# A change to a kernel

A Trainium2 kernel in raw Bass for eight cores. Each change is traced through the code before it is run; then its result is given, and at the end why.

## The inputs

The reference program's inputs, by name, type and shape, before any split over the cores:

~~~text
x: float32 [128, 32, 512]
itok_B_0_15: int32 [128]
itok_B_0_2: int32 [128]
L0_cond_weights: float32 [16, 32, 32]
L0_attn_w_qkv: float32 [6144, 512]
L0_attn_w_dense: float32 [512, 4096]
L0_cond2_W: float32 [512, 512]
L0_cond2_lora_A: float32 [5, 512, 32]
L0_cond2_lora_B_w: float32 [512, 32]
L0_ffn_qweight: int32 [512, 512]
L0_ffn_scale: float32 []
L0_ffn_zero_point: float32 []
L0_ffn_bias: float32 [512]
~~~

## The kernel

This version passes the check below. Parts that the changes do not touch are left out, as marked.

~~~python
from contextlib import ExitStack
import numpy as np
import concourse.bass as bass
from concourse import mybir
from concourse.alu_op_type import AluOpType as ALU
CORES = 8
P = 128
def build_program(nc, shapes):
    f32, f16, i32 = mybir.dt.float32, mybir.dt.float16, mybir.dt.int32
    ACT = mybir.ActivationFunctionType
    AX = mybir.AxisListType
    B, S, E, NCOND, NLAB, R, KV, G = shapes
    D = P
    TB = P // S
    TOK = B * S
    NT = TOK // P
    NC = E // P
    WT = G + 2 + NC
    VT, KT, QT, DT = 0, 1, 2, 2 + G
    PAIRS = WT // 2
    QKV_PAIRS = DT // 2
    GROUP = 6
    PROJ = G + 2
    NJ = 4
    SPLIT = 2.0 ** 15
# ... lines 26 to 33 left out
    cond_rows = ext("cond_rows", [P, NT + 1], i32)
    label_rows = ext("label_rows", [P, NT], i32)
    w_cond = ext("w_cond", [NCOND, S, S])
    w_base = ext("w_base", [P, NC, E])
    q_ffn = ext("q_ffn", [P, NC, E], i32)
# ... lines 39 to 46 left out
    with ctx:
# ... lines 48 to 72 left out
        rows = sb("rows", [P, NT], i32)
        cond = sb("cond", [P, NT + 1], i32)
        label = sb("label", [P, NT], i32)
# ... lines 76 to 94 left out
        ident = sb("ident", [P, P])
# ... lines 96 to 99 left out
        gall = [sb(f"gall{m}", [P, P * GROUP]) for m in range(2)]
        wsc = [sb(f"wsc{j}", [P, 13]) for j in range(KV + 1)]
        wts = [sb(f"wts{j}", [P, 3]) for j in range(KV + 1)]
        fsum = sb("fsum", [P, 22])
        turn_in = [sb(f"turn_in{m}", [P, P]) for m in range(4)]
        turn_max = [sb(f"turn_max{m}", [P, 1]) for m in range(4)]
        turn_diag = [sb(f"turn_diag{m}", [P, 8]) for m in range(4)]
        ones = sb("ones", [P, P])
        xsc = sb("xsc", [P, 12])
        pP = [pb(f"pP{m}") for m in range(2)]
        pA = [pb(f"pA{m}") for m in range(2)]
        pD = [pb(f"pD{m}") for m in range(2)]
        pS = pb("pS")
        pT = pb("pT")
        pT16 = pT[:, :].bitcast(f16)
        pC = [*pP, pT, pS]
        pM = [*pA, *pD]
        pE = [pS, *pA, pT]
        pY = [*pP, *pA]
        pL = [pS, pD[1]]
        pTurn = [pT, pS, pS, pT]
        names = """wcond_in fsc_in label_in idx_in la_in lb_in bias_in xt_in out_done
# ... lines 122 to 128 stand in the diff
            x2_max x2_scaled x_hi x_lo xb_ready low_done low_sel low_full low_hi low_lo low_t lowt_copied
            y_done ot_ready""".split()
        s = {n: ctx.enter_context(nc.semaphore(n)) for n in names}
        gath_in = [ctx.enter_context(nc.semaphore(f"gath_in{n}")) for n in range(NT)]
        x_in = [ctx.enter_context(nc.semaphore(f"x_in{n}")) for n in range(2)]
        quant_in = [ctx.enter_context(nc.semaphore(f"quant_in{c}")) for c in range(NC)]
        base_in = [ctx.enter_context(nc.semaphore(f"base_in{c}")) for c in range(NC)]
        w_first = [ctx.enter_context(nc.semaphore(f"w_first{k}")) for k in range(QKV_PAIRS)]
        wq_in = [ctx.enter_context(nc.semaphore(f"wq_in{m}")) for m in range(3)]
        wd_in = [ctx.enter_context(nc.semaphore(f"wd_in{m}")) for m in range(3)]
        IDENT_TURN = 2
        WARM = 9
        out_parts = [(c, slice(0, TOK)) for c in range(NC - 1)] + [
            (NC - 1, slice(0, TOK // 2)), (NC - 1, slice(TOK // 2, TOK))]
        def pair32(i, k):
            if k < QKV_PAIRS:
# ... lines 145 to 148 left out
        def pair_scale(i, k):
            if k < QKV_PAIRS:
                return wts[i][:, min(k, 1):min(k, 1) + 1]
            return wts[i + 1][:, 2:3]
        def high_of_pair(i, k):
            if k >= QKV_PAIRS:
                return s["wd_hi"], i * (PAIRS - QKV_PAIRS) + k - QKV_PAIRS + 1
            return (s["w0_hi"], k + 1) if i == 0 else (s["wq_hi"], (i - 1) * QKV_PAIRS + k + 1)
        def scaled_pair(i, k):
            if k >= QKV_PAIRS:
                return s["wd_scaled"], i * (PAIRS - QKV_PAIRS) + k - QKV_PAIRS + 1
            return s["wq_scaled"], (i - 1) * QKV_PAIRS + k + 1
        def low_of_pair(i, k):
            if k >= QKV_PAIRS:
# ... lines 163 to 169 stand in the diff
        def pDense(i, c):
            return pP[3 - c] if i == KV - 2 and c >= 2 else pD[c % 2]
        turned_bank = pS[:, :].rearrange("p (b t) -> p b t", b=B)
        def chunked(ap):
            return ap.rearrange("p (c d) -> p c d", c=NC)
        block = ctx.enter_context(nc.Block())
        @block.sync
        def _(sp):
            def load_qkv(i):
                if i == 2:
                    sp.wait_ge(s["xmax_ready"], 2)
                    sp.wait_ge(s["c_done"], NT)
                if i >= 3:
                    sp.wait_ge(*low_of_pair(i - 3, QKV_PAIRS - 1))
                sp.dma_start(WQ[i % 3][:, :, :], weights[i, :, 0:DT, :]).then_inc(wq_in[i % 3], 16)
            def load_dense(i):
                if i >= 3:
                    sp.wait_ge(*low_of_pair(i - 3, PAIRS - 1))
                sp.dma_start(WD[i % 3][:, :, :], weights[i, :, DT:WT, :]).then_inc(wd_in[i % 3], 16)
            def load_fold(c):
                sp.dma_start(FQ[:, c, :].bitcast(i32), q_ffn[:, c, :]).then_inc(quant_in[c], 16)
# ... lines 191 to 193 left out
            def group_rows_out(j):
                sp.wait_ge(s["group_max"], group_parts(j))
                sp.dma_start(group_rows[j], gmax[j % 2][:, :]).then_inc(s["group_out"], 16)
            def group_rows_in(j):
                sp.wait_ge(s["group_out"], 16 * j)
                if j >= 3:
                    sp.wait_ge(s["wscale_ready"], j)
                sp.dma_start(gall[j % 2][:, :], group_rows[j].rearrange("p c -> (p c)").unsqueeze(0).to_broadcast(
                    [P, P * GROUP])).then_inc(s["group_in"], 16)
# ... lines 203 to 248 left out
        def _(pool):
# ... lines 250 to 261 left out
            turn(pool.memset(ident[:, :], 0.0))
            turn(pool.affine_select(out=ident[:, :], in_=ident[:, :], compare_op=ALU.not_equal, fill=1.0, base=0,
                                    pattern=[[-1, P]], channel_multiplier=1))
            assert turns[0] == IDENT_TURN
            pool.memset(ones[:, :], 1.0).then_inc(s["ones_ready"], 1)
# ... lines 267 to 278 left out
            for i in range(KV):
                if i + 1 < KV:
                    for k in range(QKV_PAIRS):
                        weight_low(i + 1, k)
                for k in range(QKV_PAIRS, PAIRS):
                    weight_low(i, k)
            pool.wait_ge(s["bias_in"], 16)
            for c in range(NC):
                pool.wait_ge(s["x2_done"], KV * NC - NC + c + 1)
                pool.tensor_scalar(XB[:, c, :], X2[:, c, :], bias[:, c:c + 1], None, ALU.add).then_inc(s["xb_ready"], 1)
        @block.scalar
        def _(act):
            act.dma_start(cond[:, :], cond_rows).then_inc(s["idx_in"], 16)
            act.dma_start(fsc[:, :], ffn_affine.to_broadcast([P, 2])).then_inc(s["fsc_in"], 16)
# ... lines 293 to 300 stand in the diff
                    act.wait_ge(s["p_done"], (i - 1) * PROJ)
                if i >= 2 and k == QKV_PAIRS:
                    act.wait_ge(s["d_done"], (i - 1) * NC)
                act.activation(pair16(i, k, 0), pair32(i, k), ACT.Copy, scale=pair_scale(i, k)
                               ).then_inc(high_of_pair(i, k)[0], 1)
                if i > 0 or k >= QKV_PAIRS:
                    act.activation(pair32(i, k), pair32(i, k), ACT.Copy, scale=pair_scale(i, k)
                                   ).then_inc(scaled_pair(i, k)[0], 1)
            def projected(i, t):
                n = i * PROJ + t
                act.wait_ge(s["p_done"], n + 1)
                src = pP[t % 2][:, :]
                if t == VT:
                    dst, src = VHL[i % 2][:, 0, :, :], src.rearrange("p (n d) -> p n d", n=NT)
# ... lines 315 to 322 left out
            def exponentials(i):
                act.wait_ge(s["s_sub"], i + 1)
                act.activation(turned_bank, S2[:, :, :], ACT.Exp, scale=wsc[i][:, 11:12]).then_inc(s["exp_done"], 1)
# ... lines 326 to 345 left out
            act.activation(ident16[:, :], ident[:, :], ACT.Copy).then_inc(s["ident16_ready"], 1)
            act.wait_ge(s["bd_clear"], 1)
            for h in range(2):
# ... lines 349 to 351 left out
                for a in range(TB):
# ... lines 353 to 361 left out
            weight_high(0, 0)
# ... lines 363 to 365 left out
            for t in range(PROJ):
                projected(0, t)
                if t == KT:
                    weight_high(0, 1)
                    weight_high(0, 2)
                    folded()
                if t == QT + 2:
                    weight_high(1, 0)
            weight_high(1, 1)
            weight_high(1, 2)
            folded_rows()
            exponentials(0)
            projected(1, VT)
            for i in range(1, KV):
                more = i + 1 < KV
                if i > 1:
                    projected(i, VT)
                projected(i, KT)
                if i == 1:
                    probabilities_high(0)
                if i == KV - 1:
                    folded_high(0)
# ... lines 388 to 400 stand in the diff
                    for j in range(TB):
                        attended(i - 1, j)
                if more and i > 2:
                    weight_high(i + 1, 0)
                projected(i, QT + 2)
                if i == 1:
                    weight_high(0, QKV_PAIRS + 1)
                if more and i > 2:
                    weight_high(i + 1, 1)
                if not more:
                    weight_high(i, QKV_PAIRS)
                projected(i, QT + 3)
                if not more:
                    weight_high(i, QKV_PAIRS + 1)
                if i <= 2:
                    weight_high(i + 1, 0)
                    weight_high(i + 1, 1)
# ... lines 418 to 426 stand in the diff
            for j in range(TB):
                attended(end, j)
            act.wait_ge(s["x2_scaled"], 1)
            for c in range(NC):
                act.wait_ge(s["x2_done"], end * NC + c + 1)
                act.activation(XHL[:, 0, c, :], X2[:, c, :], ACT.Copy, scale=xsc[:, 8:9]).then_inc(s["x_hi"], 1)
            act.wait_ge(s["low_full"], 1)
            act.activation(LOWS[:, :, 0::2, :], LOWF[:, :, :].unsqueeze(2).to_broadcast([P, NT, 2, R]),
                           ACT.Copy).then_inc(s["low_hi"], 1)
            act.wait_ge(s["low_t"], 1)
            act.activation(LOWT[:, :], pT16[:, 0:TOK], ACT.Copy).then_inc(s["lowt_copied"], 1)
        @block.vector
        def _(dve):
            links = [0]
            def chained(instructions):
                for ins in instructions:
                    links[0] += 1
                    ins.then_inc(s["chain"], 1)
                    dve.wait_ge(s["chain"], links[0])
            def powers(src, power, inverse):
                yield dve.tensor_scalar(power, src, 1e-30, 2.0, ALU.max, ALU.mult)
                yield dve.tensor_scalar(power.bitcast(i32), power.bitcast(i32), 0x7F800000, None, ALU.bitwise_and)
                yield dve.tensor_scalar(inverse.bitcast(i32), power.bitcast(i32), -1.0, float(254 << 23),
                                        ALU.mult, ALU.add)
            def absmax(dst, src):
                return dve.tensor_reduce(dst, src, AX.X, ALU.max, apply_absolute_value=True)
            def flat(ap):
                return ap.rearrange("p a b -> p (a b)")
            for m in range(2):
                dve.memset(gmax[m][:, :], 0.0).then_inc(s["clear_done"], 1)
            for m in range(4):
                dve.memset(turn_in[m][:, :], 0.0).then_inc(s["clear_done"], 1)
            dve.wait_ge(s["clear_done"], 6)
            dve.wait_ge(s["idx_in"], 16)
            dve.tensor_scalar(rows[:, :], cond[:, 0:NT], float(S), cond[:, NT:NT + 1], ALU.mult, ALU.add).then_inc(s["rows_ready"], 1)
            def dequantize(c):
                if c == 0:
                    dve.wait_ge(s["fsc_in"], 16)
# ... lines 465 to 473 stand in the diff
                if i == 0 and k < QKV_PAIRS:
                    dve.wait_ge(w_first[k], 16)
                elif k < QKV_PAIRS:
                    dve.wait_ge(wq_in[i % 3], 16 * ((i + 2) // 3))
                else:
                    dve.wait_ge(wd_in[i % 3], 16 * (i // 3 + 1))
                return absmax(dst, flat(pair32(i, k)))
            def group_max(i, k):
                j = i if k < QKV_PAIRS else i + 1
                column = 0 if k == 0 else k + 1
                if j >= 3 and k == (0 if j < KV else QKV_PAIRS):
                    dve.wait_ge(s["group_out"], 16 * (j - 2))
                pair_max(i, k, gmax[j % 2][:, column:column + 1]).then_inc(s["group_max"], 1)
            for c in range(2):
                dequantize(c)
            half = NT // 2
            dve.wait_ge(s["wcond_in"], 16)
            absmax(turn_in[0][:, 1:2], wcond[:, :]).then_inc(s["turn_ready"], 1)
            for n in range(2):
                dve.wait_ge(x_in[n], 16)
                absmax(xmaxs[:, n:n + 1], flat(XN[:, n * half:(n + 1) * half, :])).then_inc(s["xmax_ready"], 1)
            pair_max(0, 0, turn_in[0][:, 2:3]).then_inc(s["turn_ready"], 1)
            dve.wait_ge(s["xmax_ready"], 2)
            dve.tensor_reduce(turn_in[0][:, 0:1], xmaxs[:, 0:2], AX.X, ALU.max).then_inc(s["turn_ready"], 1)
            def scores_scales(j):
                sc = wsc[j]
# ... lines 500 to 516 stand in the diff
                    dense_scale.then_inc(s["chain"], 1)
                    links[0] += 1
                    scores_scales(j)
                else:
                    chained([dense_scale])
            def low(dst, src, high, done, scale=EVAC):
                dve.scalar_tensor_tensor(dst, src, scale, high, ALU.mult, ALU.subtract).then_inc(s[done], 1)
            def projected(i, t):
                dve.wait_ge(s["p_hi"], i * PROJ + t + 1)
                src = pP[t % 2][:, :]
                if t == VT:
                    low(VHL[i % 2][:, 1, :, :], src.rearrange("p (n d) -> p n d", n=NT), VHL[i % 2][:, 0, :, :], "p_lo")
                    return
                hl = [KHL[:, h, :, :] if t == KT else QHL[:, h, :, t - QT, :] for h in range(2)]
                low(hl[1], src.rearrange("p (b t) -> p b t", b=B), hl[0], "p_lo")
            def attended(i, j):
                dve.wait_ge(s["a_hi"], i * TB + j + 1)
                low(attention(i)[:, 1, :, j * P:(j + 1) * P], pE[j][:, :].rearrange("p (g t) -> p g t", g=G),
                    attention(i)[:, 0, :, j * P:(j + 1) * P], "a_lo", 1.0)
            def update(i, c):
# ... lines 537 to 539 left out
                dve.scalar_tensor_tensor(X2[:, c, :], pDense(i, c)[:, :], wsc[i + 1][:, 12:13], X2[:, c, :],
                                         ALU.mult, ALU.add).then_inc(s["x2_done"], 1)
            def spread(row):
                return row[:, :].unsqueeze(2).to_broadcast([P, B, S])
            def scores(i):
# ... lines 545 to 547 left out
                dve.tensor_tensor(S1[:, :, :], turned_bank,
                                  mask[:, :].unsqueeze(1).to_broadcast([P, B, S]), ALU.add).then_inc(s["s_read"], 1)
# ... lines 550 to 552 left out
                chained([dve.tensor_reduce(smax[:, :], turned_bank, AX.X, ALU.max)])
                dve.tensor_tensor(S2[:, :, :], turned_bank, spread(smax), ALU.subtract).then_inc(s["s_sub"], 1)
            def probabilities(i):
                dve.wait_ge(s["exp_done"], i + 1)
                chained([dve.tensor_reduce(ssum[:, :], turned_bank, AX.X, ALU.add)])
                chained([dve.reciprocal(srec[:, :], ssum[:, :])])
                dve.tensor_tensor(PR[:, :, :], turned_bank, spread(srec), ALU.mult).then_inc(s["p_norm"], 1)
# ... lines 560 to 565 left out
            spread_max(0, 3)
            dequantize(2)
            dve.wait_ge(s["turn_all"], 1)
            dve.tensor_scalar(bounds[:, 0:3], pTurn[0][:, P:P + 3], 1e-30, 2.0, ALU.max, ALU.mult).then_inc(s["turn_read"], 1)
            dve.wait_ge(s["turn_read"], 1)
            chained([dve.tensor_scalar(bounds[:, 0:3].bitcast(i32), bounds[:, 0:3].bitcast(i32), 0x7F800000, None,
                                       ALU.bitwise_and)])
            chained([dve.tensor_scalar(bounds[:, 4:5], bounds[:, 0:1], bounds[:, 1:2], float(S), ALU.mult, ALU.mult)])
            chained([dve.tensor_scalar(bounds[:, 5:6].bitcast(i32), bounds[:, 4:5].bitcast(i32), -1.0,
                                       float(254 << 23), ALU.mult, ALU.add)])
            dve.tensor_scalar(bounds[:, 6:7], bounds[:, 5:6], SPLIT, None, ALU.mult).then_inc(s["cscale_ready"], 1)
            dve.tensor_scalar(wsc[0][:, 3:4], bounds[:, 2:3], 1.0, None, ALU.mult).then_inc(s["turn_read"], 1)
            chained([dve.tensor_scalar(wsc[0][:, 6:7].bitcast(i32), bounds[:, 2:3].bitcast(i32), -1.0,
                                       float(254 << 23), ALU.mult, ALU.add)])
            dve.tensor_scalar(wts[0][:, 0:1], wsc[0][:, 6:7], SPLIT, None, ALU.mult).then_inc(s["wscale_ready"], 1)
# ... lines 581 to 586 left out
            def first_low(k):
                dve.wait_ge(s["wscale_ready"], min(k, 1) + 1)
# ... lines 589 to 595 left out
            for k in range(1, QKV_PAIRS):
                pair_max(0, k, turn_in[1][:, k - 1:k]).then_inc(s["turn_ready"], 1)
            dequantize(3)
            projected(0, VT)
            spread_max(1, 2)
            dve.wait_ge(s["turn_all"], 2)
            dve.tensor_reduce(wsc[0][:, 1:2], pTurn[1][:, P:P + 2], AX.X, ALU.max).then_inc(s["turn_read"], 1)
            dve.wait_ge(s["turn_read"], 3)
            chained(powers(wsc[0][:, 1:2], wsc[0][:, 4:5], wsc[0][:, 7:8]))
            dve.tensor_scalar(wts[0][:, 1:2], wsc[0][:, 7:8], SPLIT, None, ALU.mult).then_inc(s["wscale_ready"], 1)
# ... lines 606 to 608 left out
            def second_scales():
                sc = wsc[1]
                dve.wait_ge(s["turn_all"], 3)
                dve.tensor_reduce(sc[:, 1:2], pTurn[2][:, P + 1:P + 3], AX.X, ALU.max).then_inc(s["turn_read"], 1)
                dve.tensor_scalar(sc[:, 0:1], pTurn[2][:, P:P + 1], 1.0, None, ALU.mult).then_inc(s["turn_read"], 1)
                dve.wait_ge(s["turn_read"], 5)
                chained(powers(sc[:, 0:2], sc[:, 3:5], sc[:, 6:8]))
                dve.tensor_scalar(wts[1][:, 0:2], sc[:, 6:8], SPLIT, None, ALU.mult).then_inc(s["w1scale_ready"], 1)
                scores_scales(1)
            def one_hot():
                dve.wait_ge(s["label_in"], 16)
                for l in range(NLAB):
                    dve.tensor_scalar(onehot[:, :, l], label[:, :], float(l), EVAC, ALU.is_equal, ALU.mult
                                      ).then_inc(s["onehot_ready"], 1)
            def folded_max(n, src):
                absmax(fsum[:, n:n + 1], src).then_inc(s["f_part"], 1)
            def folded_scales():
# ... lines 626 to 628 left out
                chained([dve.tensor_reduce(fsum[:, 19:21], fall.rearrange("q (p c) -> q c p", p=P)[:, 0:2, :],
                                           AX.X, ALU.max)])
                chained([dve.tensor_reduce(fsum[:, 5:7], fall.rearrange("q (p c) -> q c p", p=P)[:, 2:4, :],
                                           AX.X, ALU.max)])
                chained([dve.tensor_reduce(fsum[:, 4:5], fsum[:, 19:21], AX.X, ALU.max)])
                chained(powers(largest, power, inverse))
                chained([dve.tensor_scalar(both, power[:, 1:2], power[:, 2:3], 1.0 / (EVAC * SPLIT), ALU.mult, ALU.mult)])
                chained([dve.tensor_tensor(common, power[:, 0:1], both, ALU.max)])
                chained([dve.tensor_scalar(undo.bitcast(i32), common.bitcast(i32), -1.0, float(254 << 23), ALU.mult, ALU.add)])
                dve.tensor_scalar(fsum[:, 13:14], undo, SPLIT, None, ALU.mult).then_inc(s["f_scaled"], 1)
                dve.tensor_scalar(fsum[:, 14:15], inverse[:, 1:2], SPLIT, None, ALU.mult).then_inc(s["f_scaled"], 1)
# ... lines 640 to 653 left out
            def next_max(pairs):
                for pair in pairs:
                    if pair is not None:
                        group_max(*pair)
# ... lines 658 to 666 left out
            def first_step():
                for k in range(QKV_PAIRS):
                    if k == 2:
                        projected(0, QT)
                    pair_max(1, k, turn_in[2][:, k:k + 1]).then_inc(s["turn_ready"], 1)
                projected(0, QT + 1)
                spread_max(2, 3)
                scores_scales(0)
                group_max(0, QKV_PAIRS)
                second_scales()
                projected(0, QT + 2)
                group_max(0, QKV_PAIRS + 1)
                projected(0, QT + 3)
                group_max(2, 0)
                group_max(2, 1)
# ... lines 682 to 688 stand in the diff
            def value_max():
                dve.wait_ge(s["p_done"], (KV - 1) * PROJ + VT + 1)
                absmax(turn_in[3][:, NC:NC + 1], pP[VT % 2][:, :]).then_inc(s["x2_max"], 1)
            def residual_max(c):
                dve.wait_ge(s["x2_done"], (KV - 2) * NC + c + 1)
                absmax(turn_in[3][:, c:c + 1], X2[:, c, :]).then_inc(s["x2_max"], 1)
            first_step()
            for i in range(1, KV):
                more = i + 1 < KV
                if i == KV - 1:
                    dve.wait_ge(s["p_hi"], i * PROJ + VT + 1)
# ... lines 700 to 714 stand in the diff
                    attended(i - 1, 0)
# ... lines 716 to 722 stand in the diff
                    attended(i - 1, 2)
                    attended(i - 1, 3)
                next_max(ahead[0:1] if i > 1 else [])
                projected(i, QT + 1)
# ... lines 727 to 733 stand in the diff
                    folded_lows(0)
                if more:
                    attended(i - 1, 2)
                if i > 1:
                    next_max(ahead[1:2])
                projected(i, QT + 2)
                if more:
                    attended(i - 1, 3)
                next_max(ahead[2:3] if i > 1 else [])
# ... lines 743 to 762 stand in the diff
            probabilities(end)
            update(end - 1, 1)
            probabilities_low(end)
            residual_max(0)
            update(end - 1, 2)
            residual_max(1)
            for j in range(TB):
                attended(end, j)
            update(end - 1, NC - 1)
            for c in range(2, NC):
# ... lines 773 to 783 stand in the diff
            chained(powers(xsc[:, 5:6], xsc[:, 6:7], xsc[:, 7:8]))
            dve.tensor_scalar(xsc[:, 8:9], xsc[:, 7:8], SPLIT, None, ALU.mult).then_inc(s["x2_scaled"], 1)
            dve.tensor_scalar(xsc[:, 9:10], xsc[:, 6:7], fsum[:, 17:18], SPLIT ** -2, ALU.mult, ALU.mult
                              ).then_inc(s["x2_scaled"], 1)
            dve.wait_ge(s["x2_scaled"], 2)
            for c in range(1, NC):
                update(end, c)
                dve.wait_ge(s["x_hi"], c)
                dve.scalar_tensor_tensor(XHL[:, 1, c - 1, :], X2[:, c - 1, :], xsc[:, 8:9], XHL[:, 0, c - 1, :],
                                         ALU.mult, ALU.subtract).then_inc(s["x_lo"], 1)
            dve.wait_ge(s["x_hi"], NC)
            dve.scalar_tensor_tensor(XHL[:, 1, NC - 1, :], X2[:, NC - 1, :], xsc[:, 8:9], XHL[:, 0, NC - 1, :],
                                     ALU.mult, ALU.subtract).then_inc(s["x_lo"], 1)
            dve.wait_ge(s["onehot_ready"], NLAB)
# ... lines 798 to 805 left out
            dve.tensor_reduce(LOWF[:, :, :], LOWM[:, :, :, :].rearrange("p n l r -> p n r l"), AX.X, ALU.add
# ... lines 807 to 810 left out
            for c, tokens in out_parts:
                dve.wait_ge(s["xb_ready"], c + 1)
                dve.wait_ge(s["y_done"], c + 1)
                dve.scalar_tensor_tensor(XB[:, c, tokens], pY[c][:, tokens], xsc[:, 9:10], XB[:, c, tokens], ALU.mult, ALU.add
                                         ).then_inc(s["ot_ready"], 1)
        @block.tensor
        def _(pe):
            mm = nc.tensor.matmul
            def fold(mc, between=None):
                pe.wait_ge(base_in[mc], 16)
                pe.wait_ge(s["ffn_ready"], mc + 1)
                for ic in range(NC):
                    last = mm(pM[ic][:, :], FB[:, mc, ic * P:(ic + 1) * P], FQ[:, mc, :],
                              start=(mc == 0), stop=(mc == NC - 1))
                    if mc == NC - 1:
                        last.then_inc(s["m_done"], 1)
                    if ic == 0 and between:
                        between()
            pe.wait_ge(s["warm_ready"], 1)
            for n in range(WARM):
# ... lines 831 to 838 stand in the diff
                pe.wait_ge(s["bd_ready"], TB * (n // (NT // 2) + 1))
                pe.wait_ge(x_in[n // (NT // 2)], 16)
                if n == 2:
                    pe.wait_ge(s["turn_read"], 1)
                for c in range(NC):
                    last = mm(pC[n][:, c * P:(c + 1) * P], XN[:, n, c * P:(c + 1) * P], bd[:, n, :], start=True, stop=True)
                last.then_inc(s["c_done"], 1)
            fold(0)
            fold(1)
            mix(0)
            mix(1)
            pe.wait_ge(s["pool_turn"], IDENT_TURN)
            pe.wait_ge(s["ones_ready"], 1)
            pe.wait_ge(s["turn_ready"], 3)
            turn(0)
            fold(2, lambda: spread(0, 3))
# ... lines 855 to 862 left out
            def values(i):
                weights_split(i, VT // 2)
                bank_free(i, VT)
                for n in range(NT):
                    if i == 0:
                        pe.wait_ge(s["c_lo"], n + 1)
                    for c in range(NC):
                        for h, w in HL:
                            last = mm(pP[VT % 2][:, n * D:(n + 1) * D], CHL[:, h, c, n * P:(n + 1) * P],
# ... lines 872 to 874 left out
            def project(i, t, between=None, chunk=NC // 2):
# ... lines 876 to 879 left out
                for c in range(NC):
                    for w, h in HL:
                        last = mm(pP[t % 2][:, :], WS[i % 2][:, t, w, c, :], CHL[:, h, c, :],
                                  start=(c == 0 and w + h == 0), stop=(c == NC - 1 and w == 1))
                    if c == chunk and between:
                        between()
                last.then_inc(s["p_done"], 1)
            def scores(i):
                pe.wait_ge(s["p_lo"], (i + 1) * PROJ)
                if i > 0:
                    pe.wait_ge(s["a_lo"], (i - 1) * TB + 1)
                for n in range(NT):
                    for q, k in HL:
                        for j in range(TB):
                            b = n * TB + j
                            last = mm(pS[j * S:(j + 1) * S, n * P:(n + 1) * P], KHL[:, k, b, :],
                                      QHL[:, q, b, :, :].rearrange("p g t -> p (g t)"),
                                      start=(q + k == 0), stop=(q == 1))
                last.then_inc(s["s_done"], 1)
            def attend(i):
                if i == 0:
                    pe.wait_ge(s["m_copied"], NC + 1)
                pe.wait_ge(s["pr_lo"], i + 1)
                for n in range(NT):
                    for v, p in HL:
                        for j in range(TB):
                            rows = slice(j * S, (j + 1) * S)
                            last = mm(pE[j][:, :].rearrange("p (g n s) -> p n g s", g=G, n=NT)[:, n, :, :],
                                      VHL[i % 2][rows, v, n, :], PHL[rows, p, n, :, :],
                                      start=(v + p == 0), stop=(v == 1))
                last.then_inc(s["a_done"], 1)
            def dense(i, c, pieces=range(2)):
                if 0 in pieces:
                    weights_split(i, (DT + c) // 2)
                    if i == KV - 1 and c < 2:
                        pe.wait_ge(s["x2_done"], i * NC + c - 3)
                    elif not (i == KV - 2 and c >= 2) and i * NC + c >= 2:
                        pe.wait_ge(s["x2_done"], i * NC + c - 1)
                    spans = [slice(j * P, (j + 1) * P) for j in range(TB)] if (i, c) == (KV - 1, 0) else [slice(0, TOK)]
                    for j, tokens in enumerate(spans):
                        pe.wait_ge(s["a_hi"], (i + 1) * TB - len(spans) + j + 1)
                        for g in range(G):
                            for w in range(2):
                                mm(pDense(i, c)[:, tokens], WS[i % 2][:, DT + c, w, g, :], attention(i)[:, 0, g, tokens],
                                   start=(j == 0 and g == 0 and w == 0), stop=False)
                if 1 in pieces:
                    pe.wait_ge(s["a_lo"], (i + 1) * TB)
                    for g in range(G):
                        last = mm(pDense(i, c)[:, :], WS[i % 2][:, DT + c, 0, g, :], attention(i)[:, 1, g, :],
                                  start=False, stop=(g == G - 1))
                    last.then_inc(s["d_done"], 1)
            def fold_rows():
                pe.wait_ge(s["lb_in"], 16)
                for mc in range(NC):
                    last = mm(pT[:, :], LBN[:, mc, :], FQ[:, mc, :], start=(mc == 0), stop=(mc == NC - 1))
                last.then_inc(s["m_done"], 1)
            def turn_first():
                pe.wait_ge(s["turn_ready"], 5)
# ... lines 938 to 940 left out
            spread(1, 2)
            fold(3)
            def turn_second():
                pe.wait_ge(s["turn_read"], 3)
                pe.wait_ge(s["turn_ready"], 8)
# ... lines 946 to 949 left out
            project(0, QT + 3, lambda: spread(2, 3), 0)
            fold_rows()
            pe.wait_ge(s["turn_read"], 5)
            scores(0)
            for i in range(1, KV):
                values(i)
                project(i, KT)
                if i > 1:
                    attend(i - 1)
                project(i, QT)
                project(i, QT + 1)
                if i == 1:
                    attend(i - 1)
                project(i, QT + 2)
                project(i, QT + 3)
                if i < KV - 1:
# ... lines 966 to 971 stand in the diff
            scores(end)
            dense(end - 1, 0, [1])
            dense(end - 1, 1)
            dense(end - 1, 2)
            dense(end - 1, 3, [0])
            attend(end)
            dense(end - 1, 3, [1])
            for c in range(NC):
                dense(end, c)
                if c == 0:
# ... lines 982 to 988 stand in the diff
                              start=(ic == 0 and w + h == 0), stop=(ic == NC - 1 and w == 1))
                if ic == NC - 1:
                    last.then_inc(s["y_done"], 1)
            pe.wait_ge(s["m_lo"], 4)
            pe.wait_ge(s["x_lo"], 1)
            for oc in range(NC):
                feed_forward(0, oc)
            pe.wait_ge(s["x_lo"], NC)
            for n in range(NT):
                at = n % 2 * NLAB * R
                for ic in range(NC):
                    for h, w in HL:
                        last = mm(pL[n // 2][:, at:at + NLAB * R], XHL[:, h, ic, n * P:(n + 1) * P], LAHL[:, w, ic, :],
                                  start=(ic == 0 and h + w == 0), stop=(ic == NC - 1 and h == 1))
# ... lines 1003 to 1015 left out
            for c in range(NC):
                mm(pY[c][:, :], BST[:, c * P:(c + 1) * P], LOWT[:, :], start=False, stop=False)
            for oc in range(NC):
                feed_forward(NC - 1, oc)
def kernel(x, itok_B_0_15, itok_B_0_2, L0_cond_weights, L0_attn_w_qkv, L0_attn_w_dense, L0_cond2_W,
# ... lines 1021 to 1024 left out
    B, S, E = x.shape
    lora_a = np.asarray(L0_cond2_lora_A)
    NLAB, _, R = lora_a.shape
    KV, G = 8, 4
    NC, BC = E // P, B // CORES
    NT, TB = BC * S // P, P // S
# ... lines 1031 to 1038 left out
    def per_token(idx):
        return np.ascontiguousarray(np.repeat(idx.reshape(NT, TB), S, axis=1).T)
    def turned(a):
        return np.ascontiguousarray(a.reshape(NT, TB, -1).transpose(1, 0, 2).reshape(a.shape))
# ... lines 1043 to 1053 left out
    position = np.tile(np.arange(S, dtype=np.int32), TB).reshape(P, 1)
    cond, label = np.asarray(itok_B_0_15), np.asarray(itok_B_0_2)
    in_maps = []
    for core in range(CORES):
# ... lines 1058 to 1068 left out
    return np.concatenate(parts, axis=0)
~~~

## The check

Each version is built for the chip and then run in the instruction-level simulator with its race detector on. The run must end, and the outputs must be finite and agree with the reference within bounds. A version can fail by a data race, a semaphore race, a deadlock, NaN or inf, wrong values, a read of memory that it has not written, or a refusal by the build. The simulator fills memory that was never written with NaN and refuses most reads of bytes that still belong to an earlier tile.

## Change 1, to the kernel above

~~~diff
--- before.py
+++ after.py
@@ -122,7 +122,7 @@
             warm_ready rows_ready pool_turn ident16_ready bd_clear bd_ready chain clear_done ones_ready
             xmax_ready cscale_ready c_done c_hi c_lo
             turn_ready turn_t turn_diag_ready turn_all turn_read
-            group_max group_out group_in wscale_ready w1scale_ready w0_hi w0_lo wq_hi wd_hi wq_scaled wd_scaled wq_lo wd_lo
+            group_max group_out group_in wscale_ready w1scale_ready d1scale_ready w0_hi w0_lo wq_hi wd_hi wq_scaled wd_scaled wq_lo wd_lo
             p_done p_hi p_lo s_done s_read s_sub exp_done p_full pr_hi pr_lo
             s_turned p_norm a_done a_hi a_lo d_done x2_done
             ffn_ready m_done m_copied f_part f_out f_in f_scaled m_hi m_lo onehot_ready
@@ -163,7 +163,7 @@
                 return s["wd_lo"], i * (PAIRS - QKV_PAIRS) + k - QKV_PAIRS + 1
             return (s["w0_lo"], k + 1) if i == 0 else (s["wq_lo"], (i - 1) * QKV_PAIRS + k + 1)
         def group_parts(j):
-            return sum((QKV_PAIRS if 1 < n < KV else 0) + PAIRS - QKV_PAIRS for n in range(1, j + 1))
+            return sum((QKV_PAIRS if 1 < n < KV else 0) + (PAIRS - QKV_PAIRS if n != 2 else 0) for n in range(1, j + 1))
         def attention(i):
             return AHL if i < KV - 1 else QHL[:, :, :, :, :].rearrange("p h b g s -> p h (b g s)").rearrange(
                 "p h (g t) -> p h g t", g=G)
@@ -293,8 +293,8 @@
             act.dma_start(wcond[:, :], w_cond.rearrange("n c d -> (n c d)").rearrange("(p f) -> p f", p=P)).then_inc(s["wcond_in"], 16)
             def weight_high(i, k):
                 group = i if k < QKV_PAIRS else i + 1
-                if i == 1 and k < QKV_PAIRS:
-                    act.wait_ge(s["w1scale_ready"], 1)
+                if i == 1:
+                    act.wait_ge(s["w1scale_ready" if k < QKV_PAIRS else "d1scale_ready"], 1)
                 else:
                     act.wait_ge(s["wscale_ready"], 1 if i == 0 and k == 0 else 2 if i == 0 and k < QKV_PAIRS else group + 2)
                 if i >= 2 and k == 0:
@@ -388,13 +388,13 @@
                 if i > 1:
                     attended(i - 1, 0)
                 projected(i, QT)
-                if i == 1:
-                    weight_high(0, QKV_PAIRS)
                 if i > 1:
                     attended(i - 1, 1)
                     attended(i - 1, 2)
                     attended(i - 1, 3)
                 projected(i, QT + 1)
+                if i == 1:
+                    weight_high(0, QKV_PAIRS)
                 if i == KV - 1:
                     folded_high(1)
                 if i == 1:
@@ -418,9 +418,11 @@
                 if more:
                     weight_high(i + 1, 2)
                 exponentials(i)
-                if more:
+                if 1 < i < KV - 1:
                     weight_high(i, QKV_PAIRS)
                 probabilities_high(i)
+                if i == 1:
+                    weight_high(i, QKV_PAIRS)
                 if more:
                     weight_high(i, QKV_PAIRS + 1)
             end = KV - 1
@@ -465,9 +467,9 @@
                 dve.wait_ge(quant_in[c], 16)
                 dve.tensor_scalar(FQ[:, c, :], FQ[:, c, :].bitcast(i32), fsc[:, 1:2], fsc[:, 0:1],
                                   ALU.subtract, ALU.mult).then_inc(s["ffn_ready"], 1)
-            def spread_max(m, count):
-                dve.wait_ge(s["turn_t"], m + 1)
-                chained([dve.tensor_reduce(turn_max[m][:, :], pTurn[m][:, 0:P], AX.X, ALU.max)])
+            def spread_max(m, count, bank=None, n=None):
+                dve.wait_ge(s["turn_t"], (m if n is None else n) + 1)
+                chained([dve.tensor_reduce(turn_max[m][:, :], pTurn[m if bank is None else bank][:, 0:P], AX.X, ALU.max)])
                 dve.tensor_scalar(turn_diag[m][:, 0:count], ident[:, 0:count], turn_max[m][:, 0:1], None, ALU.mult
                                   ).then_inc(s["turn_diag_ready"], 1)
             def pair_max(i, k, dst):
@@ -500,17 +502,30 @@
                 chained([dve.tensor_scalar(sc[:, 9:11], sc[:, 3:5], bounds[:, 4:5], E / SPLIT, ALU.mult, ALU.mult)])
                 chained([dve.tensor_scalar(sc[:, 11:12], sc[:, 9:10], sc[:, 10:11], float(D) ** -0.5,
                                            ALU.mult, ALU.mult)])
-            def weight_scales(j):
+            def part_scales(j, a, b, ready):
+                sc = wsc[j]
+                chained([dve.tensor_scalar(sc[:, 3 + a:3 + b], sc[:, a:b], 1e-30, 2.0, ALU.max, ALU.mult)])
+                chained([dve.tensor_scalar(sc[:, 3 + a:3 + b].bitcast(i32), sc[:, 3 + a:3 + b].bitcast(i32), 0x7F800000, None,
+                                           ALU.bitwise_and)])
+                dve.tensor_scalar(wts[j][:, a:b].bitcast(i32), sc[:, 3 + a:3 + b].bitcast(i32), -1.0, float((254 + 15) << 23),
+                                  ALU.mult, ALU.add).then_inc(s[ready], 1)
+            def second_dense_scale():
+                sc = wsc[2]
+                dve.wait_ge(s["turn_all"], 4)
+                dve.tensor_reduce(sc[:, 2:3], pTurn[0][:, P:P + 2], AX.X, ALU.max).then_inc(s["turn_read"], 1)
+                dve.wait_ge(s["turn_read"], 6)
+                part_scales(2, 2, 3, "d1scale_ready")
+                chained([dve.tensor_scalar(sc[:, 12:13], sc[:, 5:6], wsc[1][:, 9:10], 1.0 / SPLIT, ALU.mult, ALU.mult)])
+            def weight_scales(j, b=3):
                 sc = wsc[j]
                 dve.wait_ge(s["group_in"], 16 * j)
                 a = 2 if j == 1 else 0
-                chained([dve.tensor_reduce(sc[:, a:3], gall[j % 2][:, :].rearrange("q (p c m) -> q c p m", p=P, c=3)[:, a:3, :, :],
+                chained([dve.tensor_reduce(sc[:, a:b], gall[j % 2][:, :].rearrange("q (p c m) -> q c p m", p=P, c=3)[:, a:b, :, :],
                                            AX.XY, ALU.max)])
-                chained([dve.tensor_scalar(sc[:, 3 + a:6], sc[:, a:3], 1e-30, 2.0, ALU.max, ALU.mult)])
-                chained([dve.tensor_scalar(sc[:, 3 + a:6].bitcast(i32), sc[:, 3 + a:6].bitcast(i32), 0x7F800000, None,
-                                           ALU.bitwise_and)])
-                dve.tensor_scalar(wts[j][:, a:3].bitcast(i32), sc[:, 3 + a:6].bitcast(i32), -1.0, float((254 + 15) << 23),
-                                  ALU.mult, ALU.add).then_inc(s["wscale_ready"], 1)
+                part_scales(j, a, b, "wscale_ready")
+                if b < 3:
+                    scores_scales(j)
+                    return
                 dense_scale = dve.tensor_scalar(sc[:, 12:13], sc[:, 5:6], wsc[j - 1][:, 9:10], 1.0 / SPLIT,
                                                 ALU.mult, ALU.mult)
                 if 1 < j < KV:
@@ -682,7 +697,6 @@
                 scores(0)
                 group_max(2, 2)
                 projected(1, VT)
-                group_max(1, QKV_PAIRS)
                 projected(1, KT)
                 probabilities(0)
                 probabilities_low(0)
@@ -700,15 +714,21 @@
                     value_max()
                 if i > 1:
                     projected(i, VT)
+                if i == 2:
+                    group_max(2, QKV_PAIRS)
                 ahead = [(i + 2, k) for k in range(QKV_PAIRS)] if i + 2 < KV else []
-                ahead += [(i + 1, k) for k in range(QKV_PAIRS, PAIRS)] if more else []
+                ahead += [(i + 1, k) for k in range(QKV_PAIRS, PAIRS)] if more and i > 1 else []
                 if i + 2 == KV:
                     ahead = [None, None, None, *ahead]
                 folded_part(i)
+                if i == 3:
+                    one_hot()
                 if i == KV - 2:
                     folded_scales()
                 if i > 1:
                     projected(i, KT)
+                if i == 2:
+                    group_max(2, QKV_PAIRS + 1)
                 if i > 2:
                     weight_scales(i + 1)
                 if i > 1:
@@ -716,7 +736,6 @@
                 projected(i, QT)
                 if i == 1:
                     weight_scales(1)
-                    group_max(1, QKV_PAIRS + 1)
                 if i > 1:
                     attended(i - 1, 1)
                 if i == KV - 1:
@@ -727,7 +746,9 @@
                 if i == 2:
                     weight_scales(i + 1)
                 if i == 1:
-                    one_hot()
+                    for k in range(QKV_PAIRS, PAIRS):
+                        pair_max(1, k, turn_in[1][:, k - QKV_PAIRS:k - QKV_PAIRS + 1]).then_inc(s["turn_ready"], 1)
+                    weight_scales(2, 2)
                     attended(i - 1, 0)
                     attended(i - 1, 1)
                 if i == KV - 1:
@@ -743,20 +764,22 @@
                 if i == KV - 1:
                     folded_lows(1)
                 projected(i, QT + 3)
-                next_max(ahead[3:4] if i > 1 else [])
-                if i == 1:
-                    weight_scales(2)
+                next_max(ahead[3:4] if i > 1 else ahead[0:1])
                 if more:
                     update(i - 1, 0)
                     scores(i)
                     update(i - 1, 1)
-                    next_max(ahead[4:5] if i > 1 else ahead[0:1])
+                    if i == 1:
+                        spread_max(1, 2, 0, 3)
+                    next_max(ahead[4:5] if i > 1 else ahead[1:2])
                     probabilities(i)
                     update(i - 1, 2)
                     probabilities_low(i)
+                    if i == 1:
+                        second_dense_scale()
                     update(i - 1, 3)
                     if i == 1:
-                        next_max(ahead[1:])
+                        next_max(ahead[2:3])
             end = KV - 1
             scores(end)
             update(end - 1, 0)
@@ -773,11 +796,11 @@
                 residual_max(c)
             end = KV - 1
             update(end, 0)
-            spread_max(3, NC + 1)
-            dve.wait_ge(s["turn_all"], 4)
+            spread_max(3, NC + 1, n=4)
+            dve.wait_ge(s["turn_all"], 5)
             dve.tensor_reduce(xsc[:, 2:3], pTurn[3][:, P:P + NC], AX.X, ALU.max).then_inc(s["turn_read"], 1)
             dve.tensor_scalar(xsc[:, 3:4], pTurn[3][:, P + NC:P + NC + 1], 1.0, None, ALU.mult).then_inc(s["turn_read"], 1)
-            dve.wait_ge(s["turn_read"], 7)
+            dve.wait_ge(s["turn_read"], 8)
             chained([dve.tensor_scalar(xsc[:, 4:5], xsc[:, 3:4], wsc[KV][:, 12:13], EVAC * SPLIT * G * D,
                                        ALU.mult, ALU.mult)])
             chained([dve.tensor_tensor(xsc[:, 5:6], xsc[:, 4:5], xsc[:, 2:3], ALU.add)])
@@ -831,8 +854,8 @@
                 mm(pT[:, :], CHL[:, 0, 0, 0:P], CHL[:, 0, 0, :], start=True, stop=True)
             def turn(m):
                 mm(pTurn[m][:, 0:P], turn_in[m][:, :], ident[:, :], start=True, stop=True).then_inc(s["turn_t"], 1)
-            def spread(m, count):
-                pe.wait_ge(s["turn_diag_ready"], m + 1)
+            def spread(m, count, n=None):
+                pe.wait_ge(s["turn_diag_ready"], n or m + 1)
                 mm(pTurn[m][:, P:P + count], ones[:, :], turn_diag[m][:, 0:count], start=True, stop=True
                    ).then_inc(s["turn_all"], 1)
             def mix(n):
@@ -966,6 +989,14 @@
                     dense(i - 1, 0)
                     scores(i)
                     for c in range(1, NC):
+                        if i == 1 and c == 2:
+                            pe.wait_ge(s["a_lo"], TB)
+                            pe.wait_ge(s["turn_ready"], 10)
+                            mm(pTurn[0][:, 0:P], turn_in[1][:, :], ident[:, :], start=True, stop=True).then_inc(s["turn_t"], 1)
+                        if i == 1 and c == 3:
+                            pe.wait_ge(s["turn_diag_ready"], 4)
+                            mm(pTurn[0][:, P:P + 2], ones[:, :], turn_diag[1][:, 0:2], start=True, stop=True
+                               ).then_inc(s["turn_all"], 1)
                         dense(i - 1, c)
             end = KV - 1
             dense(end - 1, 0, [0])
@@ -982,7 +1013,7 @@
                     pe.wait_ge(s["x2_max"], NC + 1)
                     turn(3)
                 if c == 1:
-                    spread(3, NC + 1)
+                    spread(3, NC + 1, 5)
             def feed_forward(ic, oc):
                 for w, h in HL:
                     last = mm(pY[oc][:, :], MHL[:, w, ic, oc * P:(oc + 1) * P], XHL[:, h, ic, :],
~~~

### Trace

1. Hunks in order.
 - Names: adds semaphore `d1scale_ready`.
 - `group_parts`: drops two parts for n = 2.
 - `weight_high`: the i = 1 dense pairs leave `wscale_ready` and wait on `d1scale_ready`.
 - Scalar, loop: `weight_high(0, 3)` moves after `projected(1, QT + 1)`; `weight_high(1, 3)` moves after `probabilities_high(1)`.
 - `spread_max`: optional bank and turn number.
 - `part_scales`, `second_dense_scale`, `weight_scales(j, b)`: touch `wsc[2]`, `wts[2]`, bank pT through `pTurn[0]`, and `turn_all`/`turn_read`.
 - Vector schedule: the maxima of pairs (1,3) and (1,4) go to `turn_in[1]`; (2,3) and (2,4) move to i = 2; `one_hot` moves to i = 3.
 - Vector, end: counts become turn_t 5, turn_all 5 and turn_read 8.
 - Tensor: `spread` takes n; two new matmuls into `pTurn[0]` stand before dense(0,2) and dense(0,3); the last spread uses 5.

2. Shapes. Four banks in `pE`, indexed by j in range(TB), and `pY`/`pC` indexed by NC and NT are consistent with TB = 4, NC = 4, NT = 4. With G = 4, WT = 10, PAIRS = 5, QKV_PAIRS = 3, PROJ = 6 and KV = 8.

3. Do the group counts agree? `group_parts(1)` = 2, `(2)` = 2 + 3 = 5, `(3)` = 10. Vector produces (0,3), (0,4), then (2,0), (2,1), (2,2), which is 5. At i = 1 `ahead` is only (3,0), (3,1), (3,2), taken by `[0:1]`, `[1:2]` and `[2:3]`. At i = 2 `group_max(2, 3)` and `group_max(2, 4)` make 10, before any (4,k). Column numbers are 0, 2, 3 for QKV and 4, 5 for dense. Group 2 leaves columns 4 and 5 at their memset zero, and `weight_scales(2, 2)` reads c = 0 and 1 only, which is columns 0 to 3. The counts close.

4. Do the scale counts agree? `wscale_ready` gets 1 and 2 from the first scales, 3 from `weight_scales(1)`, 4 from `weight_scales(2, 2)` and 5 from `weight_scales(3)`. `weight_high(2, 0)` waits for group + 2 = 4, and `weight_high(0, 3)` waits for 3. `weight_high(1, 3)` reads `wts[2][:, 2:3]`, whose writer is now `part_scales(2, 2, 3, "d1scale_ready")`. `group_rows_in(j)` waiting for j still names `weight_scales(j - 2)`. These agree. The SP order of the loads and row exchanges is left out, so it carries no weight here.

5. New arithmetic. `part_scales(2, 2, 3)` writes sc column 5 by chained instructions, and the following column-12 product reads column 5 after that chain. `wsc[1][:, 9:10]` was written by `scores_scales(1)`. `weight_scales(2, 2)` chains columns 3 and 4 before `scores_scales(2)` reads them. Each read has its writer and a wait between; the Trainium skill's VectorE page warns that a same-engine read needs this wait, and it stands.

6. Turn semaphores. `turn_ready`: 3, 5, 8, then two new increments give 10, which Tensor awaits. `turn_t`: three turns, the new one 4, `turn(3)` 5. `turn_diag_ready` and `turn_all`: the new ones are 4, the last 5. `turn_read`: 1, 2, 3, 5, then 6, then 8. All waits match. `turn_in[1]` is rewritten after Vector saw turn_t 2, and `turn_diag[1]` after it saw turn_all 2, so the old Tensor reads are finished.

7. Can the new turn deadlock? Vector: update(0,0), scores(1), update(0,1), `spread_max(1, 2, 0, 3)` awaiting turn_t 4. Tensor: dense(0,0), scores(1), dense(0,1), wait a_lo 4 and turn_ready 10, turn. Vector's attended(0,0..3) and both `pair_max` calls come before its update(0,0). dense(0,2) needs x2_done 1, already posted. Then Tensor awaits diag 4, which Vector posts before `probabilities(1)`. `second_dense_scale` awaits turn_all 4, which Tensor posts before dense(0,3), and update(0,3) comes after it. Scalar reaches `weight_high(1, 3)` only after `probabilities_high(1)`, so it does not hold up exponentials(1). There is no cycle in the printed lines.

8. Is bank pT free when the new turn writes it? `pTurn[0]` is pT, and so is `pE[3]`. attend(0) wrote pT; its readers are Scalar's and Vector's attended(0,3). Vector's a_lo 4 follows a_hi 4, so `pe.wait_ge(s["a_lo"], TB)` closes the write-after-read. The second matmul, into columns P to P+1, follows diag 4, which follows the chained reduce over columns 0 to P-1. The entry side is ordered.

9. Is pT released before its next Tensor write? The last Vector read is in `second_dense_scale`: `dve.tensor_reduce(sc[:, 2:3], pTurn[0][:, P:P + 2], AX.X, ALU.max).then_inc(s["turn_read"], 1)`. It stands after `probabilities_low(i)` at i = 1. The next Tensor writer is attend(1), in trip i = 2 after `project(i, KT)`: its j = 3 matmul writes `pE[3][:, :]`, the whole 512-column layout of pT, columns 128 and 129 included.

10. What does attend(1) wait for? Its lines are all printed: for i = 1 only `pe.wait_ge(s["pr_lo"], i + 1)`, which is 2. The name and the Vector order tie pr_lo 2 to `probabilities_low(1)`, whose body is left out; that instruction is issued before the reduce. An increment made by an earlier Vector instruction proves nothing about a later one. No `turn_read` wait for 6 appears on Tensor; the printed ones are 1, 3 and 5.

11. Could another wait between order it? After the new spread, Tensor runs dense(0,3), with x2_done ≥ 2 from update(0,1), then values(2) and project(2,KT).
 - x2_done 2 precedes the reduce on Vector.
 - values(2) and project(2,KT) use weight pair 0 of i = 2, whose Scalar conversion follows projected(1,QT+3) and waits for `wscale_ready` 4. Pool treats (2,0) ahead of (1,3). Neither passes through `d1scale_ready`.
 - The bodies of `bank_free` and `weights_split` are left out. The needs of pP[0] and pP[1] are the releases by projected(1,QT+2) and projected(1,QT+3), all earlier on Vector. projected(2,VT) is the first later release, and the bank for KT is the other one.
 - update(0,3), which follows the reduce, posts x2_done 4. The first printed Tensor wait above 2 after this is in dense(1,c), well after attend(1).

 No printed line orders the reduce before the write.

12. How do they meet? Vector posts pr_lo 2 and goes on to the reduce; Tensor, released by the same post, sends its first four matmuls to pS, pA[0], pA[1] and pT. Even where timing lets the reduce finish first, nothing orders the pair. The Trainium skill's PSUM page says that TensorE writing and VectorE reading one bank and quadrant at once raises a collision with wrong data, and that the hardware does not arbitrate.

13. Remaining places. `one_hot` at i = 3 only feeds Vector work at the end, which awaits `onehot_ready`. `gmax[1]` for group 3 is guarded by the group_out 16 wait at pair (3,0), which precedes (2,3). `weight_high(1, 4)` follows (1,3) under the same satisfied wait. `turn(3)` uses `turn_in[3]`, and its counts were closed in step 6.

14. Ranking. One fault stands: the read of pT by `second_dense_scale`, unordered with attend(1)'s write to `pE[3]`, because pr_lo is posted before that read. It does not depend on data. A hidden wait in `bank_free` or `weights_split` beyond its need would be the only escape. The forecast is a data race on bank pT in the second trip.

Verdict before the run: it fails with a data race (chance of passing: 9 in 100).

### Result

The version failed with a data race.

~~~text
PsumBankConflict: PSUM bank conflict (core 0): PE WRITE(pT) and the earlier DVE READ(pT) both use PSUM bank 7, partitions 0-31, and nothing orders them: the earlier instruction is DVE instruction #117 and engine PE is only synchronized with DVE instructions through #116.
Prior Instruction I-899 : DVE TensorReduce wait:S[turn_all]>=4 out=[dt.float32@wsc2_set+2:[[13, 128], [1, 1]]] in=[dt.float32@pT_set+128:[[512, 128], [1, 2]]] op=AluOpType.max axis=AxisListType.X  update:S[turn_read]++1
Current Instruction I-2068 :  PE Matmult out=[dt.float32@pT_set:[[512, 128], [128, 4], [1, 32]]] in=[dt.float16@PHL_set+98304:[[1024, 32], [1, 128]], dt.float16@VHL1_set+98304:[[1024, 32], [1, 128]]] start_tensor_calc=True stop_tensor_calc=False tile_size=(32, 128) tile_position=(96, 0) 
  Fi
~~~

## Trying a fix

Steps 9 to 11 found it: I-899, DVE #117, is the `turn_read` 6 reduce of `second_dense_scale`; I-2068, at tile_position (96, 0), is attend(1)'s j = 3 matmul into pT, bank 7. Tensor is synchronized only through #116. attend(1) lacks a wait for `turn_read` 6.

~~~diff
--- before.py
+++ after.py
@@ -923,4 +923,6 @@
                 if i == 0:
                     pe.wait_ge(s["m_copied"], NC + 1)
+                if i == 1:
+                    pe.wait_ge(s["turn_read"], 6)
                 pe.wait_ge(s["pr_lo"], i + 1)
                 for n in range(NT):
~~~

The sixth `turn_read` increment is the reduce's own, so the wait orders the read before every matmul of attend(1). It cannot close a cycle through the new turn: Tensor posts `turn_all` 4 before dense(0, 3), and Vector needs nothing from attend(1) to reach the reduce. Increments 7 and 8 follow Vector's own wait for 6. The remaining risk is a second fault in left-out lines that the first report hid. Chance of passing: 88 in 100.

The patched version passed the check.

The pass confirms that the added wait closes the reported race and that no later fault was hidden behind it; the patched version was not run on a chip. The patch cures the fault and keeps the whole change. The wait also holds back the first three matmuls of attend(1), j = 0 to 2 of the first pass over n = 0, which write pS and pA and not pT. The wait could stand before the first j = 3 matmul instead.

## Why change 1 failed

A Tensor write to a PSUM bank and quadrant must be ordered after the last read of the same bank and quadrant, by a wait for that read's own increment or for one that is ordered after the read. `pr_lo` 2 comes from a Vector instruction before the reduce, so it does not cover the reduce. In the kernel before the change, pT's last readers before attend(1) were the `attended(0, 3)` instructions of Scalar and Vector, and `dense(0, c)` waits for `a_lo` 4, which covered them.

The Trainium skill's PSUM page says that the hardware does not arbitrate one bank and quadrant. A chip would be harmed whenever the two meet; a matmul that lands first also destroys the maxima.

The trace in hindsight. The forecast of the trace was right. Steps 9 and 10 decided it. The result settles the doubt left in step 11: neither `bank_free` nor `weights_split` hides a wait that orders the pair. That step rested on left-out bodies. Step 12's "released by the same post" is a guess: nothing printed fixes whether Tensor is already waiting there. The pass of the patched version bears out the counts of steps 3, 4 and 6 and step 7's finding of no cycle. Recounted: `turn_ready` 10, `turn_all` 4 and 5, `turn_read` 6 and 8, `group_parts` 2, 5, 10. Step 9 overstates one matmul: a single j = 3 matmul writes the 128 columns of one n, and only the j = 3 matmuls of all four n cover the 512 columns; columns 128 and 129 do belong to n = 0.

To carry over. When a change adds a late read of a PSUM bank that another stage reuses, find the next Tensor write to that bank and check that a wait orders it after this read: a wait for the read's own increment, or for one that is ordered after the read. An increment from an instruction issued before the read does not cover it.
